# A change to a kernel

A Trainium2 kernel in Tile for eight cores. Each change is traced through the code before it is run; then its result is given, and at the end why.

## The inputs

From the reference program:

~~~python
kernel_name = 'mk_seq_preln_d1_jaxref_r4_1837bf'
_drawn_inputs = setup_float32
def setup_float32(seed: int=0):
    np.random.seed(seed)
    _w = jnp.asarray
    def _L0_attn_setup():
        import jax, jax.numpy as jnp
        import numpy as np
        MAX_WAVELENGTH = 10000.0
        NEG_INF = -1000000000.0
        def apply_rope(x):
            S, D = (x.shape[1], x.shape[-1])
            inv_freq = 1.0 / MAX_WAVELENGTH ** (jnp.arange(0, D, 2, dtype=jnp.float32) / D)
            t = jnp.arange(S, dtype=jnp.float32)[:, None] * inv_freq[None, :]
            emb = jnp.concatenate([t, t], axis=-1)
            cos = jnp.cos(emb)[None, :, None, :].astype(x.dtype)
            sin = jnp.sin(emb)[None, :, None, :].astype(x.dtype)
            x1, x2 = jnp.split(x, 2, axis=-1)
            rotated = jnp.concatenate([-x2, x1], axis=-1)
            return x * cos + rotated * sin
        key = jax.random.key(0)
        k1, k2, k3 = jax.random.split(key, 3)
        B, S, dim = (2, 512, 256)
        x = jax.random.normal(k1, (B, S, dim), dtype=jnp.float32)
        w_qkv = jax.random.normal(k2, (dim, 3 * dim), dtype=jnp.float32) * dim ** (-0.5)
        w_proj = jax.random.normal(k3, (dim, dim), dtype=jnp.float32) * dim ** (-0.5)
        b_proj = jnp.zeros((dim,), dtype=jnp.float32)
        return {'x': x, 'w_qkv': w_qkv, 'w_proj': w_proj, 'b_proj': b_proj}
    _L0_attn_in = _L0_attn_setup()
    def _L0_ffn_setup():
        import jax, jax.numpy as jnp
        import numpy as np
        INPUT_SIZE = 256
        OUTPUT_SIZE = 256
        key = jax.random.key(0)
        kx, kt, kp, ktn, kpn = jax.random.split(key, 5)
        x = jax.random.normal(kx, (8, 512, INPUT_SIZE), dtype=jnp.float32)
        theta = jax.random.normal(kt, (INPUT_SIZE, OUTPUT_SIZE), dtype=jnp.float32) * 0.02
        phi = jax.random.normal(kp, (INPUT_SIZE, OUTPUT_SIZE), dtype=jnp.float32) * 0.02
        theta_noise = jax.random.normal(ktn, (INPUT_SIZE, OUTPUT_SIZE), dtype=jnp.float32) * 0.01
        phi_noise = jax.random.normal(kpn, (INPUT_SIZE, OUTPUT_SIZE), dtype=jnp.float32) * 0.01
        return {'x': x, 'theta': theta, 'phi': phi, 'theta_noise': theta_noise, 'phi_noise': phi_noise}
    _L0_ffn_in = _L0_ffn_setup()
    _d = {'L0_attn_x': _L0_attn_in['x'], 'L0_attn_w_qkv': _L0_attn_in['w_qkv'], 'L0_attn_w_proj': _L0_attn_in['w_proj'], 'L0_attn_b_proj': _L0_attn_in['b_proj'], 'L0_ffn_theta': _L0_ffn_in['theta'], 'L0_ffn_phi': _L0_ffn_in['phi'], 'L0_ffn_theta_noise': _L0_ffn_in['theta_noise'], 'L0_ffn_phi_noise': _L0_ffn_in['phi_noise']}
    _x0 = _d['L0_attn_x']
    _d['L0_attn_x'] = jax.random.normal(jax.random.fold_in(jax.random.key(0), 1), (4, 2048, 256), dtype=_x0.dtype)
    del _x0
    return _d
def setup_float32(seed=0):
    import zlib
    import numpy as np
    out = dict(_drawn_inputs(seed))
    spreads = {'L0_attn_b_proj': (0.0, 0.1)}
    factors = {'L0_ffn_theta': 8.0, 'L0_ffn_theta_noise': 8.0}
    for name, (base, spread) in spreads.items():
        noise = np.random.default_rng([zlib.crc32(name.encode()), seed]).standard_normal(out[name].shape)
        drawn = base * np.exp(spread * noise) if base else spread * noise
        out[name] = jnp.asarray(drawn.astype(out[name].dtype))
    for name, factor in factors.items():
        out[name] = (out[name] * factor).astype(out[name].dtype)
    return out
def setup_inputs():
    return {k: jnp.asarray(v).astype(jnp.bfloat16) for k, v in setup_float32(0).items()}
~~~

## The kernel

This version passes the check below. Parts that the changes do not touch are left out, as marked.

~~~python
from contextlib import ExitStack
import numpy as np
import concourse.bass as bass
from concourse import mybir
from concourse.replica_groups import get_cc_xor_peer_info
FP32 = mybir.dt.float32
BF16 = mybir.dt.bfloat16
I32 = mybir.dt.int32
ACT = mybir.ActivationFunctionType
ALU = mybir.AluOpType
ENG = mybir.EngineType
S = 2048
D = 256
H = 16
HD = 16
NCH = 4
# ... lines 17 to 21 left out
def _tables():
# ... lines 23 to 30 left out
    mask = np.stack([2 * j + p >= k for p in range(2)]).astype(bf)
    qpos = 2 * np.arange(256).reshape(2, 128).T[:, :, None]
# ... lines 33 to 39 left out
    return ext, own, mask, mask2, early
def kernel(tc, ins, outs):
# ... lines 42 to 53 left out
    with (
        tc.sbuf_pool(name="const", bufs=1) as cst,
        tc.sbuf_pool(name="work", bufs=2) as wk,
        tc.sbuf_pool(name="pt", bufs=8) as ptp,
        tc.psum_pool(name="spool", bufs=3) as sps,
        tc.psum_pool(name="accp", bufs=1) as accps,
        tc.psum_pool(name="bgp", bufs=1) as bgps,
        ExitStack() as stack,
    ):
        stack.enter_context(tc.manual_schedule(engines={ENG.Activation, ENG.PE, ENG.DVE, ENG.Pool}))
        xs = [cst.tile([128, 4, D], BF16, name=f"xs{c}") for c in range(NCH)]
        rope = [cst.tile([128, 512], BF16, name=f"rope{c}") for c in range(NCH)]
        ropeq = [cst.tile([128, 256], BF16, name=f"ropeq{c}") for c in range(NCH)]
        early_sb = cst.tile([128, 260], BF16, name="early_sb")
        ident, ssum, sel = early_sb[:, 0:128], early_sb[:, 128:256], early_sb[:, 256:260]
        mask = cst.tile([128, 64], BF16, name="mask")
# ... lines 70 to 105 left out
        for i, nm in enumerate(["L0_ffn_theta", "L0_ffn_theta_noise", "L0_ffn_phi", "L0_ffn_phi_noise"]):
# ... lines 107 to 113 left out
        nc.sync.dma_start(out=mask[:], in_=mask_d[bass.ds(par, 1), :, :].rearrange("q p n -> (q p) n"))
        for c in range(1, NCH):
# ... lines 116 to 123 left out
        def expand_w():
            for kt in range(2):
# ... lines 126 to 128 left out
                nc.vector.tensor_scalar(wext[:, kt, :, 16:24], wv[:, :, 8:16], -1.0, None, ALU.mult)
        def wx(kind, kt, g):
            return wext[:, kt, 16 * kind + 4 * g : 16 * kind + 4 * g + 4, :].rearrange("p h d -> p (h d)")
        cs = cst.tile([128, 2, 2, D], BF16, name="cs")
        tf = [wk.tile([128, 512], FP32, name=f"tf{k}", bufs=1) for k in range(2)]
        tn = [wk.tile([128, 512], I32, name=f"tn{k}", bufs=1) for k in range(2)]
        half = wk.tile([128, 512], FP32, name="half", bufs=1)
# ... lines 136 to 147 left out
        def angle_round(k):
            nc.scalar.activation(tn[k][:], ang["ps"][:, k, :], ACT.Copy, scale=1.0 / TWO_PI)
        def angle_wrap(k):
            nc.vector.scalar_tensor_tensor(tf[k][:], tn[k][:], -TWO_PI, ang["ps"][:, k, :], ALU.mult, ALU.add)
        def angle_sin(k):
            if k == 0:
                nc.scalar.activation(half[:], tf[0][:], ACT.Sin, scale=0.5)
            else:
                nc.scalar.activation(cs[:, :, 1, :], tf[1][:].rearrange("p (a n) -> p a n", a=2), ACT.Sin)
        def angle_cos():
            h2 = half[:].rearrange("p (a n) -> p a n", a=2)
            nc.vector.scalar_tensor_tensor(cs[:, :, 0, :], h2, 2.0, h2, ALU.mult, ALU.mult)
        def load_late_weights():
# ... lines 161 to 167 left out
            nc.gpsimd.dma_start(out=bb_sb[:], in_=bproj.rearrange("(o n) -> o n", o=1).broadcast_to([128, D]))
        xnT = [cst.tile([128, 2, 512], BF16, name=f"xnT{c}") for c in range(NCH)]
        kx = [cst.tile([128, 4, 512], BF16, name=f"kx{c}") for c in range(NCH)]
        qx = [cst.tile([128, 4, 256], BF16, name=f"qx{c}") for c in range(NCH)]
        vx = [cst.tile([128, 4, H, 32], BF16, name=f"vx{c}") for c in range(NCH)]
        rbuf = cst.tile([128, 4, 8, 2, D], BF16, name="rbuf")
        def ln_stats(src, n, tag):
            st = wk.tile([128, n, 6], FP32, name=f"st{tag}")
            mv = wk.tile([128, n, 2], FP32, name=f"mv{tag}")
            for i in range(n):
                nc.vector.bn_stats(st[:, i, :], src(i))
            for i in range(n):
                nc.vector.bn_aggr(mv[:, i, :], st[:, i, :])
# ... lines 181 to 184 left out
        def sbank(dt=FP32):
            return sps.tile([128, 2, 512] if dt == FP32 else [128, 2, 1024], dt, name="s")
        turn = [0]
        def bank(early, dt=FP32):
            turn[0] += 1
            if early and turn[0] % 2:
                return sbank(dt)[:, 0, :]
            return bgps.tile([128, 512] if dt == FP32 else [128, 1024], dt, name="bg")[:]
        def prep_tasks(c, early):
# ... lines 194 to 198 left out
            def apply():
                mv, rs = sv["s"]
                for i in range(4):
                    eng = nc.vector if c == 0 or (c == 1 and i < 2) else nc.gpsimd
                    eng.tensor_scalar(
                        xn[:, i, :], xs[c][:, i, :], mv[:, i, 0:1], rs[:, i : i + 1], ALU.subtract, ALU.mult
                    )
            def vinit():
                nc.gpsimd.memset(vx[c][:, :, :, 17:32], 0.0)
                nc.gpsimd.memset(vx[c][:, :, :, 16:17], 1.0)
            def tr():
                tp = bank(early, BF16).rearrange("p (a t n) -> p a t n", a=2, t=4)
# ... lines 211 to 216 left out
            def k_mm(g, dst=None):
                sv["k"] = kp = bank(early) if dst is None else dst
                for dt in range(2):
                    nc.tensor.matmul(kp, lhsT=wx(1, dt, g), rhs=xnT[c][:, dt, :], start=dt == 0, stop=dt == 1)
            def k_mul(g):
                nc.vector.tensor_mul(kx[c][:, g, :], sv["k"], rope[c][:])
# ... lines 223 to 225 left out
            def q1(gp):
                qp = bank(early)
# ... lines 228 to 236 left out
                nc.vector.tensor_mul(
                    qe[:, 2 * gp : 2 * gp + 2, :],
                    qp.rearrange("p (b n) -> p b n", b=2),
                    ropeq[c][:].unsqueeze(1).broadcast_to([128, 2, 256]),
                )
            def q2(gp):
                qs = bank(early)
# ... lines 244 to 250 left out
                dst = qx[c][:, 2 * gp : 2 * gp + 2, :].rearrange("p g n -> p (g n)")
                if (c, gp) in ((0, 1), (1, 0)):
                    nc.scalar.copy(dst, qs)
                else:
                    nc.vector.tensor_copy(dst, qs)
            def v_mm(tp, dst=None):
                sv["v"] = vp = bank(early) if dst is None else dst
                for t in range(2):
                    for dt in range(2):
                        nc.tensor.matmul(
                            vp[:, t * 256 : t * 256 + 256],
                            lhsT=xnT[c][:, dt, (2 * tp + t) * 128 : (2 * tp + t) * 128 + 128],
                            rhs=w_sb[:, dt, 512:768],
                            start=dt == 0,
                            stop=dt == 1,
                        )
            def v_copy(tp):
                nc.vector.tensor_copy(
                    vx[c][:, 2 * tp : 2 * tp + 2, :, 0:16], sv["v"].rearrange("p (b h d) -> p b h d", b=2, d=16)
                )
            def v(tp):
                v_mm(tp)
                v_copy(tp)
            return dict(stats=stats, apply=apply, vinit=vinit, tr=tr, k=k, k_mm=k_mm, k_mul=k_mul, q1=q1, q2=q2, v=v, v_mm=v_mm, v_copy=v_copy)
# ... lines 275 to 356 stand in the diff
        nc.gpsimd.memset(flags[:], 0)
        idle = cst.tile([1, 16], BF16, name="idle")
        idles = cst.tile([1, 8, 16], BF16, name="idles")
        nc.gpsimd.memset(idles[:], 0.0)
        anyflag = cst.tile([1, 1], I32, name="anyflag")
        us = {}
        def unsafe_min():
# ... lines 364 to 383 stand in the diff
            sc = wk.tile([128, 2048], FP32, name="redo_s", bufs=1)
            pr = wk.tile([128, 2048], BF16, name="redo_p", bufs=1)
            neg = wk.tile([128, 512], FP32, name="half", bufs=1)
            nk = 512 * c + 512
            nc.vector.tensor_scalar(neg[:], mask2[:, t, :], -1.0, 1e30, ALU.add, ALU.mult)
            for g in range(4):
                for h in range(4):
                    r0 = 32 * h
                    for j in range(c + 1):
                        sp = bank(False)
                        nc.tensor.matmul(
                            sp,
                            lhsT=qx[c][r0 : r0 + 32, g, t * 128 : t * 128 + 128],
                            rhs=kx[j][r0 : r0 + 32, g, :],
                            start=True,
                            stop=True,
                            tile_position=(r0, 0),
                        )
                        dst = sc[:, j * 512 : j * 512 + 512]
                        if j < c:
                            nc.vector.tensor_copy(dst, sp)
                        else:
                            nc.vector.tensor_mul(dst, sp, mask2[:, t, :])
                            nc.vector.tensor_add(dst, dst, neg[:])
                    mx = wk.tile([128, 1], FP32, name="redo_x")
                    nc.vector.tensor_reduce(mx[:], sc[:, 0:nk], mybir.AxisListType.X, ALU.max)
                    nc.vector.tensor_scalar(mx[:], mx[:], -0.25, None, ALU.mult)
                    ls = wk.tile([128, 1], FP32, name="redo_l")
                    nc.scalar.activation(
                        pr[:, 0:nk], sc[:, 0:nk], ACT.Exp, bias=mx[:, 0:1], scale=0.25, accum_out=ls[:]
                    )
                    nc.vector.reciprocal(ls[:], ls[:])
                    nc.vector.tensor_scalar(pr[:, 0:nk], pr[:, 0:nk], ls[:, 0:1], None, ALU.mult)
                    op = bank(False)
                    for j in range(c + 1):
                        tp = sbank(BF16)[:, 0, 0:512]
                        for b in range(4):
                            col = j * 512 + b * 128
                            nc.tensor.transpose(tp[:, b * 128 : b * 128 + 128], pr[:, col : col + 128], ident)
                        pT = wk.tile([128, 512], BF16, name="redo_t")
                        nc.vector.tensor_copy(pT[:], tp)
                        for b in range(4):
                            nc.tensor.matmul(
                                op[r0 : r0 + 32, 0:128],
                                lhsT=vx[j][:, b, 4 * g + h, :],
                                rhs=pT[:, b * 128 : b * 128 + 128],
                                start=j == 0 and b == 0,
                                stop=j == c and b == 3,
                                tile_position=(0, r0),
                            )
                    nc.vector.tensor_copy(acc[r0 : r0 + 32, g, :], op[r0 : r0 + 32, 0:128])
            again = finish(c, t, acc)
            for k in ("proj", "center", "flip", "ffn", "total", "root", "close"):
                again[k]()
        def fallback():
            val = nc.values_load(anyflag[0:1, 0:1], min_val=0, max_val=1)
            with tc.If(val != 0, preferred_fallthrough_block=False):
                cc = col["cc"]
                nc.gpsimd.memset(rbuf[0:1].rearrange("p b t q d -> p (b t q) d")[:, :, 0:1], 0.0)
                nc.gpsimd.tensor_copy(idle[:], rbuf[0:1, 0, 0, 0, 0:16])
                cc.remote_dma_broadcast_einops(idles[:], idle[:], remote_sem=cc.sems[5], repeat="R p f -> S p R f")
                cc.wait_inc(cc.sems[5], 16, acquire=[idles[:]], block_collective=True)
                nc.gpsimd.tensor_copy(rbuf[0:1, 0, :, 0, 0:1], idles[0:1, :, 0:1])
                for c in range(NCH):
# ... lines 448 to 456 stand in the diff
                    )
        def spread_rec(dst, rec, i, t):
            for h in range(4):
                nc.tensor.matmul(
                    dst[32 * h : 32 * h + 32, :],
                    lhsT=rec[:, t, 4 * i + h : 4 * i + h + 1].broadcast_to([128, 32]),
                    rhs=ident,
                    start=True,
                    stop=True,
                    tile_position=(0, 32 * h),
                )
        def norm(c, gs):
            st = {}
            def n1():
                n = 4 * len(gs)
                lp = bank(False)[:, 0:32].rearrange("p (t h) -> p t h", t=2)
                row_sums(lp, c, gs)
                st["rec"] = rec = wk.tile([128, 2, 16], BF16, name="rec")
                with nc.allow_low_precision("bf16 like the probabilities"):
                    nc.vector.reciprocal(rec[:, :, 0:n], lp[:, :, 0:n])
                check_sums(rec[:, :, 0:n])
            def n2(gp):
                if gp[0] == 0:
                    on[c] = wk.tile([128, 4, 256], BF16, name="on")
                bp = bank(False)
                for i, g in enumerate(gp):
                    for t in range(2):
                        spread_rec(bp[:, i * 256 + t * 128 : i * 256 + t * 128 + 128], st["rec"], g, t)
                n = len(gp)
                nc.vector.tensor_mul(
                    on[c][:, gp[0] : gp[0] + n, :],
                    bp[:, 0 : 256 * n].rearrange("p (g n) -> p g n", g=n),
                    ob[c][:, gp[0] : gp[0] + n, :],
                )
            return n1, n2
        def finish(c, t, again=None):
            st = {}
            tt = 2 * c + t
            def proj(gs=range(4)):
                if gs[0] == 0:
                    st["pp"] = bank(False)[:, 0:256]
                    nc.tensor.matmul(st["pp"], lhsT=ones[:], rhs=b_sb[:], start=True, stop=False)
                for g in gs:
                    nc.tensor.matmul(
                        st["pp"],
                        lhsT=on[c][:, g, t * 128 : t * 128 + 128] if again is None else again[:, g, :],
# ... lines 503 to 506 left out
            def center():
                st["x1"] = x1 = wk.tile([128, D], FP32, name=f"x1{t}")
                nc.vector.tensor_add(x1[:], st["pp"], xown[:, tt, :])
# ... lines 510 to 513 left out
                st["xc"] = xc = wk.tile([128, D], BF16, name=f"xc{t}")
                nc.vector.tensor_scalar(xc[:], x1[:], mv[:, 0:1], None, ALU.subtract)
                st["rs"] = rs = wk.tile([128, 1], FP32, name=f"rt{t}")
                nc.gpsimd.tensor_scalar(rs[:], mv[:, 1:2], 1e-5, None, ALU.add)
                nc.gpsimd.tensor_tensor(rs[:], rs[:], mhalf[:, 0:1], ALU.pow)
            def flip():
                tp = bank(False, BF16)[:, 0:256]
                for dt in range(2):
                    nc.tensor.transpose(tp[:, dt * 128 : dt * 128 + 128], st["xc"][:, dt * 128 : dt * 128 + 128], ident)
                st["xT"] = wk.tile([128, 2, 128], BF16, name=f"xT{t}")
                nc.vector.tensor_copy(st["xT"][:].rearrange("p a n -> p (a n)"), tp)
            def ffn():
                fp = bank(False)
                for dt in range(2):
                    nc.tensor.matmul(
                        fp,
                        lhsT=st["xT"][:, dt, :],
                        rhs=cs[:, dt].rearrange("p a n -> p (a n)"),
                        start=dt == 0,
                        stop=dt == 1,
                    )
                st["sq"] = sq = wk.tile([128, 512], FP32, name=f"sq{t}", bufs=1)
                f = wk.tile([128, 512], FP32, name="f", bufs=1)
                nc.vector.tensor_copy(f[:], fp)
                nc.gpsimd.tensor_tensor(sq[:], f[:], f[:], ALU.mult)
            def total():
                st["v"] = v = wk.tile([128, D], FP32, name=f"v{t}", bufs=1)
                nc.vector.scalar_tensor_tensor(
                    v[:], st["sq"][:, 0:256], 1e-30, st["sq"][:, 256:512], ALU.max, ALU.add
                )
            def root():
                v = st["v"]
                nc.scalar.activation(v[:], v[:], ACT.Ln)
                nc.scalar.activation(v[:], v[:], ACT.Exp, scale=0.5)
            def close():
                nc.vector.scalar_tensor_tensor(
                    rbuf[:, 0, tt, 0, :], st["v"][:], st["rs"][:, 0:1], st["x1"][:], ALU.mult, ALU.add
                )
            return dict(proj=proj, center=center, flip=flip, ffn=ffn, total=total, root=root, close=close)
        wpc = cst.tile([128, 4, D], BF16, name="wpc")
        xb = cst.tile([128, 2, D], FP32, name="xb")
        xcT = cst.tile([128, 2, 2, 128], BF16, name="xcT")
        def center_weights():
            ws = wk.tile([128, 4], FP32, name="ws", bufs=1)
            nc.vector.tensor_reduce(ws[:], wp_sb[:], mybir.AxisListType.X, ALU.add)
            nc.vector.tensor_scalar(ws[:], ws[:], 1.0 / D, None, ALU.mult)
# ... lines 560 to 565 left out
        def center_own():
            st = wk.tile([128, 2, 6], FP32, name="st_own", bufs=1)
            mv = wk.tile([128, 2, 2], FP32, name="mv_own", bufs=1)
            xcs["x"] = xc = wk.tile([128, 4, D], BF16, name="xn")
            for t in range(2):
                nc.vector.bn_stats(st[:, t, :], xb[:, t, :])
            for t in range(2):
                nc.vector.bn_aggr(mv[:, t, :], st[:, t, :])
                nc.gpsimd.tensor_scalar(xc[:, t, :], xb[:, t, :], mv[:, t, 0:1], None, ALU.subtract)
        def flip_own():
            tp = bank(False, BF16)[:, 0:512].rearrange("p (t a n) -> p t a n", t=2, a=2)
            for t in range(2):
                for dt in range(2):
                    nc.tensor.transpose(tp[:, t, dt, :], xcs["x"][:, t, dt * 128 : dt * 128 + 128], ident)
            nc.vector.tensor_copy(xcT[:], tp)
# ... lines 581 to 596 stand in the diff
            def direct(self, t, gs):
                for g in gs:
                    nc.tensor.matmul(
                        acc2[:, t, :],
                        lhsT=on[3][:, g, t * 128 : t * 128 + 128],
                        rhs=wp_sb[:, g, :],
                        start=t + g == 0,
                        stop=g == 3,
                        skip_group_check=True,
# ... lines 606 to 614 stand in the diff
                    )
                self.st[t]["rs"] = rs = wk.tile([128, 1], FP32, name=f"rt{t}")
                nc.vector.tensor_scalar(rs[:], var, 1.0 / D, 1e-5, ALU.mult, ALU.add)
# ... lines 618 to 637 stand in the diff
                nc.vector.scalar_tensor_tensor(v[:], sq[:, 0:256], 1e-30, sq[:, 256:512], ALU.max, ALU.add)
            def root(self, t):
                v = self.st[t]["v"]
                nc.scalar.activation(v[:], v[:], ACT.Sqrt, scale=self.st[t]["rs"][:, 0:1])
            def close(self, t):
                nc.vector.tensor_add(rbuf[:, 0, 6 + t, 0, :], self.st[t]["v"][:], self.st[t]["x1"][:])
            def resid(self, t):
                self.st[t]["x1"] = x1 = wk.tile([128, D], FP32, name=f"x1{t}")
                nc.vector.tensor_add(x1[:], acc2[:, t, :], xb[:, t, :])
        T = Tail()
        ov = out.rearrange("b (t r q) d -> r b t (q d)", q=2, r=128)
        col = {}
        def open_collective():
            col["cc"] = stack.enter_context(
                tc.collective(replica_groups=[list(range(8))], shared_outs=[rbuf[:], flags[:], idles[:]], sems=7)
# ... lines 653 to 656 left out
        def send(i, ts, eng=nc.sync):
            cc = col["cc"]
            for arm in tc.SwitchCoreId([ENG.Pool, ENG.SP]):
                r = arm.logical % 8
                if r == 0:
                    if i == 0:
                        cc.wait_entry_barrier(synchronizes=[rbuf[:], flags[:], idles[:]])
                    cc.wait_inc(cc.sems[i], n_inc * len(ts), acquire=[rbuf[:, :, ts[0] : ts[-1] + 1]])
                    for t in ts:
                        eng.dma_start(
                            out=ov[:, :, t, :], in_=rbuf[:, :, t].rearrange("p b q d -> p b (q d)")
                        )
                else:
                    to = get_cc_xor_peer_info(arm.logical, r, node_id_4=arm.node_id_4)
                    for t in ts:
                        cc.remote_dma(
                            rbuf[:, r // 2, t, r % 2, :],
                            rbuf[:, 0, t, 0, :],
                            remote_sem=cc.sems[i],
                            pid=to.peer_pid,
                            routing_id=to.peer_routing_id,
                            dma_engine_mask=to.peer_dma_mask,
                        )
        P = [prep_tasks(c, c < 2) for c in range(NCH)]
        F = [[finish(c, t) for t in range(2)] for c in range(NCH - 1)]
# ... lines 682 to 693 left out
        angle_sin(1)
        P[0]["q1"](0)
        kv = sbank()
        P[0]["k_mm"](0, kv[:, 0, :])
        P[0]["v_mm"](0, kv[:, 1, :])
        P[0]["k_mul"](0)
        nc.scalar.preload_act_table_set("natural_log_exp_and_others")
        P[0]["q2"](0)
        P[0]["v_copy"](0)
        P[1]["vinit"]()
        N = {c: norm(c, [0, 1, 2, 3]) for c in range(3)}
        N3 = norm(3, [0, 1, 2])
        def fin(c, key):
            for t in range(2):
                F[c][t][key]()
# ... lines 709 to 714 stand in the diff
                1: [(P[1], "stats")],
                2: [(P[0], "q1", 1), (P[0], "k", 2)],
                3: [(P[0], "q2", 1), (P[1], "apply")],
                4: [(P[0], "k", 3), (P[2], "vinit"), (P[3], "vinit"), (load_late_weights,)],
                5: [(P[1], "tr")],
                6: [(P[1], "q1", 0), (P[1], "k", 0)],
                7: [(P[1], "q2", 0)],
            },
            1: {
                0: [(P[1], "v", 0)],
                1: [(P[1], "v", 1), (P[1], "q1", 1)],
                2: [(P[1], "k", 1)],
                3: [(P[1], "q2", 1)],
                4: [(P[1], "k", 2)],
                5: [(P[1], "k", 3)],
# ... lines 730 to 738 left out
            2: {
# ... lines 740 to 751 left out
                12: [(F[0][0], "ffn")],
                13: [(P[2], "k", 2), (P[3], "stats")],
                14: [(F[0][1], "ffn"), (P[3], "apply")],
                15: [(P[2], "k", 3)],
                16: [(fin, 0, "total")],
                17: [(f1, 1, 0)],
                18: [(fin, 0, "root")],
                19: [(P[3], "tr")],
                20: [(f1, 1, 1), (fin, 0, "close")],
# ... lines 761 to 764 left out
            3: {
# ... lines 766 to 770 left out
                5: [(F[1][0], "ffn")],
                6: [(P[3], "k", 1)],
                7: [(P[3], "q2", 1)],
                8: [(F[1][1], "ffn")],
                9: [(N[2][0],)],
                10: [(N[2][1], [0, 1])],
                11: [(N[2][1], [2, 3]), (fin, 1, "total")],
                12: [(P[3], "k", 2)],
                13: [(fin, 1, "root")],
                16: [(flip_own,)],
                14: [(P[3], "k", 3)],
                15: [(fin, 1, "close"), (send, 0, range(4))],
                17: [(f1, 2, 0)],
                18: [(f1, 2, 1)],
                19: [(F[2][0], "flip")],
                20: [(F[2][1], "flip")],
                21: [(F[2][0], "ffn")],
                22: [(F[2][1], "ffn")],
                25: [(fin, 2, "total")],
# ... lines 790 to 797 stand in the diff
        for c in range(NCH):
# ... lines 799 to 807 stand in the diff
                if isinstance(f[0], dict):
                    f[0][f[1]](*f[2:])
                else:
                    f[0](*f[1:])
            if i >= 1:
# ... lines 813 to 861 stand in the diff
~~~

## The check

Each version is built for the chip and then run in the instruction-level simulator with its race detector on. The run must end, and the outputs must be finite and agree with the reference within bounds. A version can fail by a data race, a semaphore race, a deadlock, NaN or inf, wrong values, a read of memory that it has not written, or a refusal by the build. The simulator fills memory that was never written with NaN and refuses most reads of bytes that still belong to an earlier tile. Tile gives a tile its slot at its first write; tiles of one tag take their slots in the order in which the code first writes them, while other ready work may be reordered; a deadlock over slots is found when the kernel is built.

## Change 1, to the kernel above

~~~diff
--- before.py
+++ after.py
@@ -275,82 +275,94 @@
         ob = {}
         on = {}
         acc2 = accps.tile([128, 2, 256], FP32, name="acc")
+        tok = [slice(t * 128, t * 128 + 128) for t in range(2)]
         def attn_steps(c, g):
+            b = 4 * c
             steps = []
-            for jp in range(2 * c):
-                steps.append([(2 * jp, 256, 0), (2 * jp + 1, 256, 256)])
-            steps.append([(4 * c, 256, 0), (4 * c + 1, 192, 256), (4 * c + 3, 64, 448)])
-            steps.append([(4 * c + 2, 128, 0)])
-            nseg = sum(len(s) for s in steps)
+            last = c == NCH - 1 and g == 3
+            if last:
+                full = lambda t: [([(4 * j + i, 128 * t, 128 * t + 128, 128 * i) for i in range(4)], []) for j in range(c)]
+                steps += [([(b, 0, 128, 0), (b + 1, 64, 128, 128)], [(0, 2)])] + full(0)
+                steps += [
+                    (
+                        [(b, 128, 256, 0), (b + 1, 128, 256, 128), (b + 2, 128, 256, 256), (b + 3, 192, 256, 384)],
+                        [(256, 2)],
+                    )
+                ] + full(1)
+                ends = {c: 0, 2 * c + 1: 1}
+                begins = (0, c + 1)
+            else:
+                for jp in range(2 * c):
+                    steps.append(([(2 * jp, 0, 256, 0), (2 * jp + 1, 0, 256, 256)], []))
+                steps.append(([(b, 0, 256, 0), (b + 1, 64, 256, 256), (b + 3, 192, 256, 448)], [(0, 4), (448, 1)]))
+                steps.append(([(b + 2, 128, 256, 0)], [(0, 1)]))
+                ends = {}
+                begins = (0,)
             res = []
-            seen = 0
             if g == 0:
                 ob[c] = wk.tile([128, 4, 256], BF16, name="ob")
-            for step in steps:
-                width = step[-1][2] + step[-1][1]
+            for n, (step, masks) in enumerate(steps):
+                width = step[-1][3] + step[-1][2] - step[-1][1]
                 pts = []
                 def score(hp, step=step, width=width, pts=pts):
-                    if True:
-                        sp = sbank()
-                        for kb, w, col in step:
-                            for hh in range(2):
-                                r0 = 32 * (2 * hp + hh)
-                                nc.tensor.matmul(
-                                    sp[:, hh, col : col + w],
-                                    lhsT=kx[kb // 4][r0 : r0 + 32, g, (kb % 4) * 128 : (kb % 4) * 128 + 128],
-                                    rhs=qx[c][r0 : r0 + 32, g, 256 - w : 256],
-                                    start=True,
-                                    stop=True,
-                                    tile_position=(r0, 0),
-                                )
-                        pt = ptp.tile([128, 2, 512], BF16, name="pt")
-                        nc.scalar.activation(pt[:, :, 0:width], sp[:, :, 0:width], ACT.Exp, scale=0.25)
-                        pts.append(pt)
-                def maskit(step=step, pts=pts):
+                    sp = sbank()
+                    for kb, lo, hi, col in step:
+                        for hh in range(2):
+                            r0 = 32 * (2 * hp + hh)
+                            nc.tensor.matmul(
+                                sp[:, hh, col : col + hi - lo],
+                                lhsT=kx[kb // 4][r0 : r0 + 32, g, (kb % 4) * 128 : (kb % 4) * 128 + 128],
+                                rhs=qx[c][r0 : r0 + 32, g, lo:hi],
+                                start=True,
+                                stop=True,
+                                tile_position=(r0, 0),
+                            )
+                    pt = ptp.tile([128, 2, 512], BF16, name="pt")
+                    nc.scalar.activation(pt[:, :, 0:width], sp[:, :, 0:width], ACT.Exp, scale=0.25)
+                    pts.append(pt)
+                def maskit(masks=masks, pts=pts):
                     for pt in pts:
-                        if step[0][0] == 4 * c:
-                            p2 = pt[:].rearrange("p h (s n) -> p h s n", s=2)[:, :, :, 0:64]
-                            nc.vector.tensor_tensor(
-                                p2, p2, mask[:].unsqueeze(1).unsqueeze(1).broadcast_to([128, 2, 2, 64]), ALU.mult
-                            )
-                            p1 = pt[:, :, 448:512]
-                            nc.vector.tensor_tensor(p1, p1, mask[:].unsqueeze(1).broadcast_to([128, 2, 64]), ALU.mult)
-                        elif step[0][0] == 4 * c + 2:
-                            p1 = pt[:, :, 0:64]
-                            nc.vector.tensor_tensor(p1, p1, mask[:].unsqueeze(1).broadcast_to([128, 2, 64]), ALU.mult)
-                def value(step=step, pts=pts, seen=seen):
+                        for col, k in masks:
+                            if k == 1:
+                                p = pt[:, :, col : col + 64]
+                                m = mask[:].unsqueeze(1).broadcast_to([128, 2, 64])
+                            else:
+                                p = pt[:, :, col : col + 128 * k]
+                                p = p.rearrange("p h (s n) -> p h s n", s=2)[:, :, :, 0:64]
+                                m = mask[:].unsqueeze(1).unsqueeze(1).broadcast_to([128, 2, 2, 64])
+                            nc.vector.tensor_tensor(p, p, m, ALU.mult)
+                def value(n=n, step=step, pts=pts):
                     acc = acc2[:, g % 2, :]
-                    for i, (kb, w, col) in enumerate(step):
-                        for h in range(4):
-                            nc.tensor.matmul(
-                                acc[32 * h : 32 * h + 32, 256 - w : 256],
-                                lhsT=vx[kb // 4][:, kb % 4, 4 * g + h, :],
-                                rhs=pts[h // 2][:, h % 2, col : col + w],
-                                start=seen + i == 0,
-                                stop=seen + i == nseg - 1,
-                                tile_position=(0, 32 * h),
-                                skip_group_check=True,
-                            )
-                    if seen + len(step) == nseg:
-                        if c == NCH - 1 and g == 3:
-                            for t in range(2):
-                                nc.vector.tensor_copy(
-                                    ob[c][:, g, t * 128 : t * 128 + 128], acc[:, t * 128 : t * 128 + 128]
-                                )
-                        else:
-                            nc.vector.tensor_copy(ob[c][:, g, :], acc)
+                    order = [(i, h) for i in range(len(step)) for h in range(4)]
+                    if last:
+                        order.sort(key=lambda o: o[1] // 2)
+                    for i, h in order:
+                        kb, lo, hi, col = step[i]
+                        nc.tensor.matmul(
+                            acc[32 * h : 32 * h + 32, lo:hi],
+                            lhsT=vx[kb // 4][:, kb % 4, 4 * g + h, :],
+                            rhs=pts[h // 2][:, h % 2, col : col + hi - lo],
+                            start=n in begins and i == 0,
+                            stop=(n in ends or n == len(steps) - 1) and i == len(step) - 1,
+                            tile_position=(0, 32 * h),
+                            skip_group_check=True,
+                        )
+                    if n in ends:
+                        sl = tok[ends[n]]
+                        nc.vector.tensor_copy(ob[c][:, g, sl], acc[:, sl])
+                    elif n == len(steps) - 1:
+                        nc.vector.tensor_copy(ob[c][:, g, :], acc)
                 res.append((score, maskit, value))
-                seen += len(step)
             return res
         okay = cst.tile([128, 2, 16], BF16, name="okay")
         nc.gpsimd.memset(okay[:], 1.0)
         def check_sums(rec):
-            n = rec.shape[2]
-            ok = okay[:, :, 0:n]
+            m, n = rec.shape[1:]
+            ok = okay[:, 0:m, 0:n]
             for lim, op in ((1.0 / SUM_HI, ALU.is_ge), (1.0 / SUM_LO, ALU.is_le)):
                 eq = wk.tile([128, 2, 16], BF16, name="eq")
-                nc.gpsimd.tensor_scalar(eq[:, :, 0:n], rec, lim, None, op)
-                nc.gpsimd.tensor_tensor(ok, ok, eq[:, :, 0:n], ALU.mult)
+                nc.gpsimd.tensor_scalar(eq[:, 0:m, 0:n], rec, lim, None, op)
+                nc.gpsimd.tensor_tensor(ok, ok, eq[:, 0:m, 0:n], ALU.mult)
         flag = cst.tile([1, 16], I32, name="flag")
         nc.gpsimd.memset(flag[:], 0)
         flags = cst.tile([1, 8, 16], I32, name="flags")
@@ -364,20 +376,21 @@
             us["red"] = red = wk.tile([128, 1], BF16, name="red")
             nc.vector.tensor_reduce(red[:], okay[:].rearrange("p t h -> p (t h)"), mybir.AxisListType.X, ALU.min)
         def unsafe_last(rec):
-            lim = wk.tile([128, 2, 4], BF16, name="lim", bufs=1)
-            eq = wk.tile([128, 2, 4], BF16, name="eql", bufs=1)
+            lim = wk.tile([128, 1, 4], BF16, name="lim", bufs=1)
+            eq = wk.tile([128, 1, 4], BF16, name="eql", bufs=1)
             num = wk.tile([128, 1], FP32, name="num", bufs=1)
             nc.vector.tensor_scalar(lim[:], rec[:], 1.0 / SUM_HI, 1.0 / SUM_LO, ALU.max, ALU.min)
             nc.vector.scalar_tensor_tensor(eq[:], lim[:], 1.0, rec[:], ALU.mult, ALU.is_equal, accum_out=num[:])
-            nc.vector.scalar_tensor_tensor(us["red"][:], num[:], 7.5, us["red"][:], ALU.is_ge, ALU.mult)
+            nc.vector.scalar_tensor_tensor(us["red"][:], num[:], 3.5, us["red"][:], ALU.is_ge, ALU.mult)
         def unsafe_flag(cnt):
             nc.tensor.matmul(cnt, lhsT=us["red"][:], rhs=onec[:], start=True, stop=True)
             nc.vector.tensor_scalar(flag[:, 0:1], cnt, 127.5, None, ALU.is_lt)
         def share_flag():
             cc = col["cc"]
             cc.remote_dma_broadcast_einops(flags[:], flag[:], remote_sem=cc.sems[-1], repeat="R p f -> S p R f")
+        def any_flag():
+            cc = col["cc"]
             cc.wait_inc(cc.sems[-1], 16, acquire=[flags[:]])
-        def any_flag():
             nc.vector.tensor_reduce(anyflag[:], flags[:, :, 0], mybir.AxisListType.X, ALU.max)
         def redo(c, t):
             acc = wk.tile([128, 4, 128], BF16, name="redo_o", bufs=1)
@@ -448,9 +461,8 @@
                     for t in range(2):
                         redo(c, t)
                 send(4, range(8), nc.gpsimd)
-        tok = [slice(t * 128, t * 128 + 128) for t in range(2)]
-        def row_sums(dst, c, gs):
-            for t in range(2):
+        def row_sums(dst, c, gs, ts=range(2)):
+            for t in ts:
                 for i, g in enumerate(gs):
                     nc.tensor.matmul(
                         dst[:, t, 4 * i : 4 * i + 4], lhsT=ob[c][:, g, tok[t]], rhs=sel, start=True, stop=True
@@ -581,16 +593,27 @@
         class Tail:
             def __init__(self):
                 self.st = [{}, {}]
-            def flipped(self, t, gs):
-                if gs[0] == 0 and t == 0:
-                    self.pT = bank(False).rearrange("p (t a n) -> p t a n", t=2, a=2)
+                self.pT, self.var, self.fp = [None] * 2, [None] * 2, [None] * 2
+            def sums(self, t, dst):
+                row_sums(dst, 3, [3], [t])
+                self.st[t]["rec"] = rec = wk.tile([128, 1, 4], BF16, name=f"rec3{t}", bufs=1)
+                with nc.allow_low_precision("bf16 like the probabilities"):
+                    nc.vector.reciprocal(rec[:, 0, :], dst[:, t, :])
+            def norm(self, t, dst):
+                spread_rec(dst, self.st[t]["rec"], 0, 0)
+                nc.vector.tensor_mul(on[3][:, 3, tok[t]], dst, ob[3][:, 3, tok[t]])
+            def flipped(self, t, gs, dst=None):
+                if gs[0] == 0:
+                    dst = bank(False) if dst is None else dst
+                    self.pT[t] = dst[:, 0:256].rearrange("p (a n) -> p a n", a=2)
+                    self.var[t] = dst[:, 256:257]
                 for dt in range(2):
                     for g in gs:
                         nc.tensor.matmul(
-                            self.pT[:, t, dt, :],
+                            self.pT[t][:, dt, :],
                             lhsT=wpc[:, g, dt * 128 : dt * 128 + 128],
-                            rhs=on[3][:, g, t * 128 : t * 128 + 128],
-                            start=t + dt + g == 0,
+                            rhs=on[3][:, g, tok[t]],
+                            start=dt + g == 0,
                             stop=g == 3,
                             skip_group_check=True,
                         )
@@ -606,9 +629,12 @@
                     )
             def squares(self, t):
                 self.st[t]["sqx"] = sqx = wk.tile([128, 2, 128], BF16, name="sqx")
-                nc.scalar.activation(sqx[:], self.st[t]["xT"][:], ACT.Square)
+                if t == 0:
+                    nc.vector.tensor_mul(sqx[:], self.st[t]["xT"][:], self.st[t]["xT"][:])
+                else:
+                    nc.scalar.activation(sqx[:], self.st[t]["xT"][:], ACT.Square)
             def spread(self, t):
-                var = lp[:, 1, t : t + 1]
+                var = self.var[t]
                 for dt in range(2):
                     nc.tensor.matmul(
                         var, lhsT=self.st[t]["sqx"][:, dt, :], rhs=onec[:], start=dt == 0, stop=dt == 1
@@ -618,20 +644,22 @@
                 nc.vector.reciprocal(rs[:], rs[:])
             def evac(self, t):
                 self.st[t]["xT"] = xT = wk.tile([128, 2, 128], BF16, name=f"xT{t}")
-                nc.vector.tensor_add(xT[:], self.pT[:, t], xcT[:, t])
-            def ffn(self, t):
-                fp = self.fp[t]
-                for dt in range(2):
-                    nc.tensor.matmul(
-                        fp,
-                        lhsT=self.st[t]["xT"][:, dt, :],
-                        rhs=cs[:, dt].rearrange("p a n -> p (a n)"),
-                        start=dt == 0,
-                        stop=dt == 1,
-                    )
+                nc.vector.tensor_add(xT[:], self.pT[t], xcT[:, t])
+            def ffn(self, t, dst=None):
+                self.fp[t] = fp = [bank(False)] if dst is None else dst
+                w = 512 // len(fp)
+                for i, d in enumerate(fp):
+                    for dt in range(2):
+                        nc.tensor.matmul(
+                            d[:, 0:w],
+                            lhsT=self.st[t]["xT"][:, dt, :],
+                            rhs=cs[:, dt].rearrange("p a n -> p (a n)")[:, i * w : i * w + w],
+                            start=dt == 0,
+                            stop=dt == 1,
+                        )
             def square(self, t):
                 self.st[t]["sq"] = sq = wk.tile([128, 512], FP32, name=f"sq{t}", bufs=1)
-                nc.scalar.activation(sq[:], self.fp[t], ACT.Square)
+                nc.scalar.activation(sq[:], self.fp[t][0], ACT.Square)
             def total(self, t):
                 sq = self.st[t]["sq"]
                 self.st[t]["v"] = v = wk.tile([128, D], FP32, name=f"v{t}", bufs=1)
@@ -709,6 +737,12 @@
         def f1(c, t):
             F[c][t]["proj"]()
             F[c][t]["center"]()
+        def last_sums():
+            T.sums(0, bank(False)[:, 0:8].rearrange("p (t h) -> p t h", t=2))
+            check_sums(T.st[0]["rec"][:])
+        def last_norm():
+            T.norm(0, bank(False)[:, 0:128])
+        late = {30: [(last_norm,)], 31: [(T.ffn, 0)]}
         plan = {
             0: {
                 0: [(P[0], "k", 1), (P[0], "v", 1)],
@@ -790,8 +824,9 @@
                 26: [(N3[0],)],
                 27: [(N3[1], [0, 1]), (fin, 2, "root")],
                 28: [(N3[1], [2])],
-                29: [(fin, 2, "close"), (send, 1, range(4, 6)), (T.flipped, 0, range(3))],
-                30: [(T.flipped, 1, range(3)), (unsafe_min,)],
+                29: [(fin, 2, "close"), (send, 1, range(4, 6))],
+                30: [(last_sums,)],
+                31: [(T.flipped, 0, range(4)), (T.evac, 0), (T.squares, 0)],
             },
         }
         flow = []
@@ -799,9 +834,9 @@
             i = 0
             for g in range(4):
                 for step in attn_steps(c, g):
-                    flow.append((step, plan[c].get(i, [])))
+                    flow.append((step, plan[c].get(i, []), late.get(i, []) if c == NCH - 1 else []))
                     i += 1
-        for i, (step, tasks) in enumerate(flow):
+        for i, (step, tasks, after) in enumerate(flow):
             step[0](0)
             step[0](1)
             for f in tasks:
@@ -813,49 +848,42 @@
                 flow[i - 1][0][1]()
             if i >= 2:
                 flow[i - 2][0][2]()
+            for f in after:
+                f[0](*f[1:])
+        flow[-1][0][1]()
         flow[-2][0][2]()
-        flow[-1][0][1]()
+        A = sbank()[:, 0, :]
+        T.flipped(1, range(3), A)
+        B = sbank()[:, 0, :]
+        T.var[0] = B[:, 511:512]
+        T.spread(0)
+        unsafe_min()
         flow[-1][0][2]()
-        lp = sbank()
-        T.fp = [sbank()[:, 0, :] for t in range(2)]
-        sums = lp[:, 0, 0:8].rearrange("p (t h) -> p t h", t=2)
-        rec = wk.tile([128, 2, 4], BF16, name="rec3", bufs=1)
+        T.square(0)
         nc.scalar.preload_act_table_set("sqrt_and_others")
-        row_sums(sums, 3, [3])
-        with nc.allow_low_precision("bf16 like the probabilities"):
-            nc.vector.reciprocal(rec[:], sums)
-        for t in range(2):
-            spread_rec(T.fp[t][:, 0:128], rec, 0, t)
-            nc.vector.tensor_mul(on[3][:, 3, tok[t]], T.fp[t][:, 0:128], ob[3][:, 3, tok[t]])
-        T.direct(0, range(3))
-        T.direct(1, [0])
-        T.flipped(0, [3])
-        T.evac(0)
-        T.squares(0)
-        T.direct(1, [1, 2])
-        unsafe_last(rec)
-        T.ffn(0)
-        T.square(0)
-        T.spread(0)
+        T.total(0)
+        C = sbank()[:, 0, :]
+        T.sums(1, C[:, 0:8].rearrange("p (t h) -> p t h", t=2))
+        T.root(0)
+        T.direct(0, range(4))
+        T.norm(1, B[:, 0:128])
         T.flipped(1, [3])
+        T.direct(1, range(4))
         T.evac(1)
+        T.resid(0)
+        T.close(0)
+        send(2, [6])
+        T.ffn(1, [C])
         T.squares(1)
-        T.total(0)
-        T.root(0)
-        T.direct(0, [3])
-        unsafe_flag(lp[0:1, 0, 256:257])
-        share_flag()
-        T.resid(0)
-        T.ffn(1)
         T.square(1)
-        T.close(0)
+        unsafe_last(T.st[1]["rec"])
         T.spread(1)
-        T.direct(1, [3])
         T.total(1)
         T.root(1)
         T.resid(1)
+        unsafe_flag(B[0:1, 256:257])
+        share_flag()
         T.close(1)
-        send(2, [6])
         send(3, [7])
         any_flag()
         fallback()
~~~

### Trace

1. Hunks in order.
   - `attn_steps`: steps become `(blocks, masks)` with `lo, hi`. For c=3, g=3 the steps are split by token half, with two starts in `acc2[:,1]`.
   - `check_sums`: takes any middle size.
   - `unsafe_last`: works on [128,1,4], threshold 3.5.
   - `share_flag`/`any_flag`: the wait on `sems[-1]` moves.
   - `row_sums`: gains `ts`; `tok` is defined earlier.
   - `Tail`: gains `sums` and `norm`; `pT` becomes per half. `squares(0)` goes to VectorE.
   - `last_sums`, `last_norm` and `late` are added, plan entries 29 to 31 change, and the loop gains `after`.
   - The ending is reordered over three `sbank` tiles A, B, C.

2. Ordinary steps, c=0, b=0. The first has blocks (0,0,256,0), (1,64,256,256), (3,192,256,448), width 448+64=512. Mask (0,4) views 512 columns as two of 256 and takes 0:64 and 256:320; (448,1) takes 448:512. These are the three diagonal pieces the old code masked. The second step, (2,128,256,0), has width 128 and mask 0:64. The last value has `n == len(steps) - 1` and copies the whole accumulator. Equivalent.

3. Split step list, c=3, b=12. Step n=0 holds 12 on 0:128 at column 0 and 13 on 64:128 at 128, width 192. Mask (0,2) takes 0:64 and 128:192, all written by the Exp. Steps n=1..3 hold blocks 0–3, 4–7, 8–11 at columns 0,128,256,384, width 512. Step n=4 holds 12, 13, 14 on 128:256 at 0,128,256 and 15 on 192:256 at 384, width 448. Mask (256,2) takes 256:320 and 384:448, both written and both diagonal. Steps n=5..7 repeat the full blocks for half 1. Half 0 needs no key of 14 or 15, since those began at 128 and 192 before. There are still 8 steps, so the local indices stay 24..31.

4. Does the second start destroy half 0? `begins` is (0,4). `acc2` fills one 2 KiB bank. At n=4, i=0 clears written bits per quadrant, but the Trainium skill's PSUM page says a start clears bits and leaves data. Half 0 is complete at n=3, and `if n in ends` issues its copy before value n=4. PE writing a bank that DVE reads gets a dependency within this tensor. The sort by `h // 2` is stable, so i=0 remains first in each quadrant, and block 13's 64:128 adds onto block 12's 0:128. Half 0 survives.

5. Timing of half 0. Value of local 27 runs in iteration 29, which writes `ob[3][:,3,tok[0]]`. Task 30 then runs `last_sums`: `row_sums(dst, 3, [3], [0])` writes `dst[:,0,0:4]`, and the reciprocal reads exactly that into `rec30` [128,1,4]. `late[30]` comes after value 28: `spread_rec(..., 0, 0)` indexes `rec[:,0,h]`, and the multiply writes `on[3][:,3,tok[0]]`. Groups 0–2 of `on[3]` came from tasks 27 and 28. Task 31 `flipped(0, range(4))` therefore reads only written bytes.

6. Background bank, one slot. The writers are, in order: sums, norm, flipped(0), ffn(0). Each earlier tile is read by a DVE instruction issued before the next tile's writer. Does `var[0]` survive the rotation? `self.var[0]` first names column 256 of the flipped tile, whose slot ffn(0) takes. The line `T.var[0] = B[:, 511:512]` runs before `T.spread(0)`, so the released tile is never touched. The ffn tile stays until `T.square(0)` reads `self.fp[t][0]`, and no other `bank` call lies between.

7. A, B, C in the three "s" slots. All score tiles are released by Exp instructions issued earlier on ScalarE. First writes come in the order flipped(1), spread(0), sums(1), as in the code. No later `sbank` call precedes the fallback, where all three have had their last use. No slot cycle.

8. Written bits in A. `flipped(1, range(3), A)` starts at dt=0, g=0, clearing the bank; dt=1, g=0 finds clear bits and overwrites. Between that and `flipped(1,[3])`, matmuls go to B, acc2 and C only, so the g=3 adds meet set bits. `spread(1)` writes A[:,256] with a start, but after `evac(1)` was issued, so its clearing harms nothing. In B, the starts of `norm(1)` and `unsafe_flag` follow the variance reading. In C, `ffn(1,[C])` follows the reciprocal of sums.

9. `direct` in acc2. `direct(0, range(4))` comes after the final value and its copy. Its g=0 start clears the full bank; `direct(1)` has no start, finds its 256 columns clear at g=0 and overwrites. Half 1's `on[3]` group 3 is written by `T.norm(1, ...)` before it. Results hold.

10. Engine order, since four engines are manually scheduled. ACT: last Exp, square(0), table preload, root(0), squares(1), square(1), root(1). DVE: last mask, `rs` of half 0, `unsafe_min`, last copy, total(0), reciprocal, norm multiply, evac(1), resid(0), close(0), and so on. root(0) needs total(0) and `rs`, both earlier on DVE; close(0) needs root(0), earlier on ACT. squares(1) needs evac(1), ahead of close(0) on DVE. Each edge points back in program order; no cycle appears.

11. Safety test. Half 0's group 3 enters `okay` through `check_sums(T.st[0]["rec"][:])`, m=1, n=4, before `unsafe_min`. Half 1 goes through `unsafe_last`: four elements, so a count of 4 passes 3.5. `us["red"]` is written in `unsafe_min` before its update. GpSimd sees only SBUF here. `lp` is gone from both `spread` and the flag call.

12. Flags. `share_flag` now only broadcasts; the wait for 16 with `acquire=[flags[:]]` stands first in `any_flag`, ahead of the reduce. Can core 0, waiting in `send(2)` before it broadcasts, block the others? Their sends need nothing from core 0's flag, and their flag wait follows send(3). Sends use `sems[2]` and `sems[3]`, flags `sems[6]`; no sharing. The opening of the collective is left out, and unchanged.

13. New operands: `squares(0)` multiplies bf16 SBUF tiles; `evac` has one PSUM input; the reciprocals to bf16 stand in `allow_low_precision`. SBUF growth is a few bytes.

14. No fault was found. The riskiest access is the second accumulation start at n=4 in the bank holding half 0, closed by `if n in ends` copying first and by starts clearing only bits. Next is the rotated `var[0]`, closed by its reassignment to B. The forecast is that the version passes.

Verdict before the run: it passes the check (chance of passing: 86 in 100).

### Result

The version passed the check.

## Why change 1 passed

A near version deadlocked:

~~~text
concourse.bass_interp.DeadlockException: Deadlock detected!
Tile bg_6237 (needed by I-6238, InstMatmult from kernel.py::653) is waiting for a slot of tag 'bg' (without tag= or offset=, a tile's tag is its name) of pool 'bgp' (bufs=1); all of that tag's slots are held by bg_6208.
If the tiles on a line above must be live at the same time, raise bufs= for their tag or give some of them another tag.
Core 0, ins I-6239, InstMatmult from kernel.py::653 deadlocked waiting for instruction I-6238, InstMatmult from kernel.py::653 to start in instruction I-6239
[cut]
~~~

From that version to this one:

~~~diff
--- before.py
+++ after.py
@@ -855,4 +855,6 @@
         A = sbank()[:, 0, :]
         T.flipped(1, range(3), A)
+        B = sbank()[:, 0, :]
+        T.var[0] = B[:, 511:512]
         T.spread(0)
         unsafe_min()
@@ -861,5 +863,4 @@
         nc.scalar.preload_act_table_set("sqrt_and_others")
         T.total(0)
-        B = sbank()[:, 0, :]
         C = sbank()[:, 0, :]
         T.sums(1, C[:, 0:8].rearrange("p (t h) -> p t h", t=2))
~~~

The easiest place to break is the single `bg` slot (`bufs=1`). `flipped(0, range(4))` sets `self.var[0]` to column 256 of its `bg` tile; `late` entry 31 then runs `T.ffn(0)`, whose `bank(False)` needs that same slot. A tile is released only after all its accessors, and PE is under `tc.manual_schedule`, so its instructions keep code order. `T.spread(0)` comes later on PE than `ffn(0)`.

`T.var[0] = B[:, 511:512]` moves that last access to the `sbank` tile B, so the flipped tile's last use is `evac(0)`, already issued. The rest then lines up: `ffn(0)` takes the slot and `T.square(0)` reads it.

The near version lacked the reassignment, so `spread(0)` still wrote the flipped tile. The message fits: `bg_6237`, needed by matmul I-6238, waits for tag `bg` while `bg_6208` holds the only slot, and I-6239 waits for I-6238. The message names line 653. By the hunk that begins at new line 644, that line is the matmul in `Tail.ffn`, and the near version differs only further down. Only `ffn(0)` takes its tile from `bank`, so I-6238 and I-6239 are its two matmuls, and `bg_6208` is the `bg` tile written before it, the flipped one. The deciding rule is that Tile frees a slot only after its tile's last accessor; the code's `bufs=1` gives the tag one slot, and the message shows it held.

The trace in hindsight. The forecast was right. Step 6 decided it: it asked whether `var[0]` survives the slot rotation and closed it with `T.var[0] = B[:, 511:512]`. It spoke of a released tile being touched; the near run shows the outcome is a slot deadlock at build time.

Step 12 is false in "core 0, waiting in `send(2)`": `cc.wait_inc` without `block_collective` executes nothing and itself holds no engine; later accesses to the acquired buffers wait, and the flag broadcast is not one of them. Its conclusion stands. The simulator pass settles step 7's slot order and step 10's cycle check for the build; the run on a chip is not run.

To carry over. When work is moved so that a later matmul uses a column of an earlier tile, check under manual scheduling whether another tile of a one-slot tag must be written first on the same engine: the late access keeps the slot held.
